# A change to a kernel

A Trainium2 kernel in Tile. Each change is traced through the code before it is run; then its result is given, and at the end why.

## The reference

~~~python
import numpy as np
import jax
import jax.numpy as jnp
def _softmax(x, axis=-1):
    return jax.nn.softmax(x, axis=axis)
def _gelu(x):
    return jax.nn.gelu(x, approximate=True)
def _silu(x):
    return jax.nn.silu(x)
def _sigmoid(x):
    return jax.nn.sigmoid(x)
def _layernorm(x, axis=-1, eps=1e-5):
    m = jnp.mean(x, axis=axis, keepdims=True)
    v = jnp.var(x, axis=axis, keepdims=True)
    return (x - m) / jnp.sqrt(v + eps)
def _scatter_add(tgt, idx, src, axis=0):
    return tgt.at[idx].add(src)
def _segment_sum(src, seg, n):
    return jax.ops.segment_sum(src, seg, n)
kernel_name = 'mk_conv_preact_d2_conv_nhwc384_ae73a3'
def setup_inputs(seed: int = 0):
    np.random.seed(seed)
    _w = jnp.asarray
    def _rec_inputs():
        import jax
        import jax.numpy as jnp
        _gk = jax.random.key(seed)
        x = 7.572e-06 + 1 * jax.random.normal(jax.random.fold_in(_gk, 1), (8, 56, 56, 384), jnp.float32)
        return x
    x = _rec_inputs()
    def _L0_conv_setup():
        import jax, jax.numpy as jnp
        import numpy as np
        B, H, W, C = (8, 56, 56, 384)
        HEADS, K, PAD = (12, 3, 1)
        key = jax.random.key(seed)
        k1, k2, k3, k4 = jax.random.split(key, 4)
        s = 1.0 / np.sqrt(C).astype(np.float32)
        return {'x': jax.random.normal(k1, (B, H, W, C), jnp.float32), 'Wv': jax.random.normal(k2, (C, C), jnp.float32) * s, 'Wa': jax.random.normal(k3, (K ** 4 * HEADS, C), jnp.float32) * s, 'Wo': jax.random.normal(k4, (C, C), jnp.float32) * s}
    _L0_conv_all = _L0_conv_setup()
    _L0_conv_in = {k: v for k, v in _L0_conv_all.items() if k in ('Wv', 'Wa', 'Wo', )}
    del _L0_conv_all
    def _L1_conv_setup():
        import jax, jax.numpy as jnp
        import numpy as np
        DIM = 384
        HEADS = 6
        K = 3
        key = jax.random.key(seed)
        ks = jax.random.split(key, 7)
        B, H, W, C = (16, 56, 56, DIM)
        sc = 1.0 / np.sqrt(C)
        return {'x_map': jax.random.normal(ks[0], (B, H, W, C), dtype=jnp.float32), 'W_attn': jax.random.normal(ks[1], (C, HEADS * K * K), dtype=jnp.float32) * sc, 'b_attn': jax.random.normal(ks[2], (HEADS * K * K,), dtype=jnp.float32) * 0.02, 'W_v': jax.random.normal(ks[3], (C, C), dtype=jnp.float32) * sc, 'b_v': jax.random.normal(ks[4], (C,), dtype=jnp.float32) * 0.02, 'W_proj': jax.random.normal(ks[5], (C, C), dtype=jnp.float32) * sc, 'b_proj': jax.random.normal(ks[6], (C,), dtype=jnp.float32) * 0.02}
    _L1_conv_all = _L1_conv_setup()
    _L1_conv_in = {k: v for k, v in _L1_conv_all.items() if k in ('W_attn', 'b_attn', 'W_v', 'b_v', 'W_proj', 'b_proj', )}
    del _L1_conv_all
    return {
        "x": x,
        "L0_conv_Wv": _L0_conv_in["Wv"],
        "L0_conv_Wa": _L0_conv_in["Wa"],
        "L0_conv_Wo": _L0_conv_in["Wo"],
        "L1_conv_W_attn": _L1_conv_in["W_attn"],
        "L1_conv_b_attn": _L1_conv_in["b_attn"],
        "L1_conv_W_v": _L1_conv_in["W_v"],
        "L1_conv_b_v": _L1_conv_in["b_v"],
        "L1_conv_W_proj": _L1_conv_in["W_proj"],
        "L1_conv_b_proj": _L1_conv_in["b_proj"],
    }
def reference(x, L0_conv_Wv, L0_conv_Wa, L0_conv_Wo, L1_conv_W_attn, L1_conv_b_attn, L1_conv_W_v, L1_conv_b_v, L1_conv_W_proj, L1_conv_b_proj):
    import jax
    import jax.numpy as jnp
    def _L0_conv_ref(x, Wv, Wa, Wo):
        import jax, jax.numpy as jnp
        import numpy as np
        B, H, W, C = (8, 56, 56, 384)
        HEADS, K, PAD = (12, 3, 1)
        b, h, w, c = x.shape
        heads, k, pad = (HEADS, K, PAD)
        d = c // heads
        k2 = k * k
        n = h * w
        v = jnp.einsum('bhwc,oc->bhwo', x, Wv)
        vp = jnp.pad(v, ((0, 0), (pad, pad), (pad, pad), (0, 0)))
        patches = jnp.stack([vp[:, i:i + h, j:j + w] for i in range(k) for j in range(k)], axis=3)
        v_unf = patches.reshape(b, n, k2, heads, d)
        a = jnp.einsum('bhwc,oc->bhwo', x, Wa).reshape(b, n, heads, k2, k2)
        attn = jax.nn.softmax(a * d ** (-0.5), axis=-1)
        out = jnp.einsum('bnhpq,bnqhd->bnphd', attn, v_unf).reshape(b, h, w, k2, c)
        canvas = jnp.zeros((b, h + 2 * pad, w + 2 * pad, c), x.dtype)
        p = 0
        for i in range(k):
            for j in range(k):
                canvas = canvas.at[:, i:i + h, j:j + w].add(out[:, :, :, p])
                p += 1
        y = canvas[:, pad:pad + h, pad:pad + w]
        return jnp.einsum('bhwc,oc->bhwo', y, Wo)
    def _L1_conv_ref(x_map, W_attn, b_attn, W_v, b_v, W_proj, b_proj):
        import jax, jax.numpy as jnp
        import numpy as np
        DIM = 384
        HEADS = 6
        K = 3
        B, H, W, C = x_map.shape
        k, heads = (K, HEADS)
        hd = C // heads
        pad = k // 2
        a = x_map @ W_attn + b_attn
        a = jax.nn.softmax(a.reshape(B, H * W, heads, k * k), axis=-1)
        v = x_map @ W_v + b_v
        vp = jnp.pad(v, ((0, 0), (pad, pad), (pad, pad), (0, 0)))
        patches = jnp.stack([vp[:, i:i + H, j:j + W, :] for i in range(k) for j in range(k)], axis=3)
        patches = patches.reshape(B, H * W, k * k, heads, hd)
        y = jnp.einsum('bpKhd,bphK->bphd', patches, a)
        y = y.reshape(B, H, W, C)
        return y @ W_proj + b_proj
    def _gn(v, G=32, eps=1e-5):
        B_, H_, W_, C_ = v.shape
        g = v.reshape(B_, H_, W_, G, C_ // G)
        m = jnp.mean(g, axis=(1, 2, 4), keepdims=True)
        s = jnp.var(g, axis=(1, 2, 4), keepdims=True)
        return ((g - m) / jnp.sqrt(s + eps)).reshape(v.shape)
    def _ln_c(v, eps=1e-6):
        m = jnp.mean(v, axis=-1, keepdims=True)
        s = jnp.var(v, axis=-1, keepdims=True)
        return (v - m) / jnp.sqrt(s + eps)
    def _ln_t(v, eps=1e-5):
        m = jnp.mean(v, axis=-1, keepdims=True)
        s = jnp.var(v, axis=-1, keepdims=True)
        return (v - m) / jnp.sqrt(s + eps)
    def _to_tokens(v):
        B_, H_, W_, C_ = v.shape
        return v.reshape(B_, H_ * W_, C_)
    def _from_tokens(t, like):
        return t.reshape(like.shape)
    x = x + _L0_conv_ref(_gn(x), L0_conv_Wv, L0_conv_Wa, L0_conv_Wo)
    x = x + _L1_conv_ref(_gn(x), L1_conv_W_attn, L1_conv_b_attn, L1_conv_W_v, L1_conv_b_v, L1_conv_W_proj, L1_conv_b_proj)
    return x
~~~

## The kernel

This version passes the check below. Parts that the changes do not touch are left out, as marked.

~~~python
from contextlib import ExitStack
import concourse.bass as bass
import concourse.tile as tile
from concourse import mybir
from concourse.masks import make_identity
from concourse._compat import with_exitstack
F32 = mybir.dt.float32
AF = mybir.ActivationFunctionType
ALU = mybir.AluOpType
AX = mybir.AxisListType
@with_exitstack
def two_outlook_layers(
    ctx: ExitStack,
    tc: tile.TileContext,
    x: bass.AP,
    wv0: bass.AP,
    wa0: bass.AP,
    wo0: bass.AP,
    wa1: bass.AP,
    ba1: bass.AP,
    wv1: bass.AP,
    bv1: bass.AP,
# ... lines 23 to 25 left out
):
    nc = tc.nc
    B, H, W, C = x.shape
    P = 128
    NCH = C // P
    IMG = 2
    R = IMG * H
    MARGIN = 2
    RT = R + 2 * MARGIN
    SB = 8
    NT = SB * R // P
    OVER = P - R
    NPAIR = B // IMG
    XB = 4
    NBLK = W // XB
    PX = 7
    NPX = W // PX
    T = IMG * H * PX
    G = 32
    GC = C // G
    HEADS0, HEADS1 = 12, 6
    D0, D1 = C // HEADS0, C // HEADS1
    K, K2 = 3, 9
    E0 = 2 * K - 1
    NA0 = HEADS0 * K2 * K2
    NA1 = HEADS1 * K2
    NP0 = NA0 // K
    PH = K * HEADS0
    SCALE0 = D0 ** -0.5
    EPS = 1e-5
    PY0, NPY0, SX0, SY0 = 7, 8, PX + 4, 11
    ROW0 = HEADS0 * PX
    WT = 2 * SX0 - E0
    PY1, NPY1, SX1, SY1 = 8, 7, PX + 2, 10
    ROW1 = HEADS1 * PX
    GROUPS0 = (((0, 4), (0, 4)), ((4, 7), (0, 7)), ((7, 11), (3, 7)))
    GROUPS1 = (((0, 5), (0, 5)), ((5, 10), (3, 8)))
    EP0, FIRST0 = 11, 3
    EP1, FIRST1 = 11, 4
    SLOT0, SLOT1 = EP0 * ROW0, EP1 * ROW1
    LINE0, LINE1 = SX0 * SLOT0 + ROW0, SX1 * SLOT1 + ROW1
    NTAB = 3
    xf = x.rearrange("b y x c -> (b y) x c")
    of = out.rearrange("b y x c -> (b y) x c")
    const = ctx.enter_context(tc.tile_pool(name="const", bufs=1))
    stat = ctx.enter_context(tc.tile_pool(name="stat", bufs=2))
    dram = ctx.enter_context(tc.tile_pool(name="dram", bufs=1, space=bass.MemoryType.DRAM))
    PS = bass.MemoryType.PSUM
    vtab0 = dram.tile([NPX * (R + MARGIN) + MARGIN, SX0, C], F32, name="vtab0")
    ztab0 = [dram.tile([RT + 1, LINE0], F32, name=f"ztab0_{n}") for n in range(NTAB)]
    vtab1 = dram.tile([NPX * (R + MARGIN) + MARGIN, SX1, C], F32, name="vtab1")
    ztab1 = [dram.tile([RT + 1, LINE1], F32, name=f"ztab1_{n}") for n in range(NTAB)]
    lgtab = dram.tile([NPAIR * W * R, NA1], F32, name="lgtab")
    xTs = [dram.tile([P, NCH, W * R], F32, name=f"xT_{pair}") for pair in range(NPAIR)]
    x1s = [dram.tile([NPX, P, NCH, T], F32, name=f"x1_{pair}") for pair in range(NPAIR)]
    def matmul(*args, **kwargs):
        tc.keep_in_program_order(nc.tensor.matmul(*args, **kwargs))
    def transpose(*args, **kwargs):
        tc.keep_in_program_order(nc.tensor.transpose(*args, **kwargs))
    ident = const.tile([P, P], F32, name="ident")
    make_identity(nc, ident)
    shift = const.tile([R, K, R], F32, name="shift")
# ... lines 88 to 97 left out
    PH_ALL = K * HEADS0
    inside = const.tile([R, K, PH_ALL], F32, name="inside")
    nc.gpsimd.memset(inside, 1.0)
    for b in range(IMG):
        for pi, row in ((0, b * H), (2, b * H + H - 1)):
# ... lines 103 to 106 left out
    gmat = const.tile([P, NCH, C], F32, name="gmat")
    with tc.tile_pool(name="setup", bufs=1) as setup, tc.tile_pool(
        name="ps_setup", bufs=2, space=PS
    ) as ps_setup:
        gsel = setup.tile([G, C], F32, name="gsel")
# ... lines 112 to 120 left out
        for i in range(NCH):
            pg = ps_setup.tile([P, C], F32, tag="pg", name=f"pg_{i}")
            matmul(pg, gsel[:, i * P : (i + 1) * P], gsel, start=True, stop=True)
            nc.vector.tensor_scalar_mul(gmat[:, i, :], pg, 1.0 / GC)
    NZERO = (EP0 - E0) * ROW0
    zeros = const.tile([R, NZERO], F32, name="zeros")
    nc.gpsimd.memset(zeros, 0.0)
    def fill(table, first, dims, width):
        src = zeros[: dims[0][1], :width]
        if len(dims) > 1:
            src = src.unsqueeze(1).to_broadcast([dims[0][1], dims[1][1], width])
        tc.keep_in_program_order(
            nc.sync.dma_start(bass.AP(table.tensor, table.offset + first, [*dims, [1, width]]), src)
        )
    def clear_v(table, sx, pad):
        line = sx * C
        part = line // 12
        fill(table, 0, [[(R + MARGIN) * line, NPX + 1], [part, 12 * MARGIN]], part)
        fill(table, MARGIN * line, [[line, R], [C, pad]], C)
        fill(
            table, ((NPX - 1) * (R + MARGIN) + MARGIN) * line + (sx - pad) * C,
            [[line, R], [C, pad]], C,
        )
    def clear_weights(table, line, part, sx, slot, row, first, e, ep):
        fill(table, 0, [[part, MARGIN * line // part]], part)
        fill(table, (MARGIN + R) * line, [[part, (MARGIN + 1) * line // part]], part)
        top = MARGIN * line
        fill(table, top, [[line, R]], first * row)
        fill(table, top + (first + e) * row, [[line, R], [slot, sx]], (ep - e) * row)
    def clears():
        yield 0, lambda: clear_v(vtab0, SX0, 2)
# ... lines 152 to 163 left out
    def row_on_all(src, n, name):
        t = const.tile([P, n], F32, name=name)
        nc.scalar.dma_start(t, src.rearrange("(o n) -> o n", o=1).to_broadcast([P, n]))
        return t
    eps_t = const.tile([P, 1], F32, name="eps_t")
    nc.gpsimd.memset(eps_t, EPS)
    def weight(pool, src, n, name):
        t = pool.tile([P, NCH, n], F32, name=name)
        nc.sync.dma_start(t, src.rearrange("(i p) n -> p i n", p=P))
        return t
    def norm_params(st, name, params, key):
        mv = stat.tile([P, NCH, IMG, 2], F32, tag="mv", name=f"mv_{name}")
        def over_groups(src, what):
            pg = ps.tile([P, NCH, IMG], F32, tag="t", name=f"p{what}_{name}")
            for j in range(NCH):
                for i in range(NCH):
                    matmul(
                        pg[:, j, :], gmat[:, i, j * P : (j + 1) * P], src[:, i, :],
                        start=(i == 0), stop=(i == NCH - 1),
                    )
            g = stat.tile([P, NCH, IMG], F32, tag=what, name=f"{what}_{name}")
            nc.vector.tensor_copy(g, pg)
            return g
        for i in range(NCH):
            for b in range(IMG):
                nc.vector.bn_aggr(mv[:, i, b, :], st[:, i, b, :, :])
        yield
        mean = over_groups(mv[:, :, :, 0], "gmean")
        part = stat.tile([P, NCH, IMG], F32, tag="part", name=f"part_{name}")
        nc.vector.tensor_sub(part, mv[:, :, :, 0], mean)
        nc.vector.tensor_mul(part, part, part)
        nc.vector.tensor_add(part, part, mv[:, :, :, 1])
        yield
        var = over_groups(part, "gvar")
        std = stat.tile([P, NCH, IMG], F32, tag="std", name=f"std_{name}")
        nc.scalar.activation(std, var, AF.Sqrt, bias=eps_t)
        scale = const.tile([P, NCH, IMG], F32, name=f"scale_{name}")
        nc.vector.reciprocal(scale, std)
        bias = const.tile([P, NCH, IMG], F32, name=f"bias_{name}")
        nc.vector.scalar_tensor_tensor(bias, mean, -1.0, scale, ALU.mult, ALU.mult)
        params[key] = scale, bias
        yield
    def project(dst, lhs, w, lo, n):
        for i in range(NCH):
            matmul(
                dst, lhs[:, i], w[:, i, lo : lo + n], start=(i == 0), stop=(i == NCH - 1)
            )
    def patches_of(col, pad):
        for px in range(NPX):
            sx = col - PX * px + pad
            if 0 <= sx < PX + 2 * pad:
                yield px, sx
    def parts_of(tile_no):
        done = OVER * tile_no
        yield 0, tile_no, done, R - done
        yield R - done, tile_no + 1, 0, done + OVER
    def spread(queue, table, width, col, pad, row, v):
        (px, sx), *more = patches_of(col, pad)
        n, rows = 1 + len(more), v.shape[0]
        line = width * C
        first = (px * (R + MARGIN) + MARGIN + row) * line + sx * C
        queue.dma_start(
            bass.AP(
                table.tensor, table.offset + first,
                [[line, rows], [(R + MARGIN) * line - PX * C, n], [1, C]],
            ),
            v.unsqueeze(1).to_broadcast([rows, n, C]),
        )
    def bands(queue, z, table, line, slot, row, top, groups, b, py, npy, sx):
        for (s0, s1), (m0, m1) in groups:
            first = (b * H + top + s0) * line + (m0 - s0) * row
            queue.dma_start(
                z[s0 * sx : s1 * sx, :, m0 * row : m1 * row],
                bass.AP(
                    table.tensor, table.offset + first + bands.at[row],
                    [[slot, (s1 - s0) * sx], [py * line, npy], [1, (m1 - m0) * row]],
                ),
            )
    bands.at = {ROW0: (FIRST0 + E0 - 1) * ROW0, ROW1: (FIRST1 + K - 1) * ROW1}
    class Jobs:
        def __init__(self):
            self.queue = []
        def add(self, due, job):
            self.queue.append((due, job))
        def run(self, step, n):
            while n and self.queue and (step is None or self.queue[0][0] <= step):
                self.queue.pop(0)[1]()
                n -= 1
    ps = ctx.enter_context(tc.tile_pool(name="ps", bufs=1, space=PS))
    NLG, NC = 3, 2
    patch = ctx.enter_context(tc.tile_pool(name="patch", bufs=2))
    zs = [patch.tile([P, NPY0, PY0 * ROW0], F32, name=f"z_{n}", bufs=1) for n in range(2)]
    jobs = Jobs()
# ... lines 257 to 259 left out
    bo_t = const.tile([P, NCH], F32, name="bo1_t")
    nc.scalar.dma_start(bo_t, bo1.rearrange("(i p) -> p i", p=P))
    def patch_tiles(name, b):
        return patch.tile([SX0 * SY0, NPY0, C], F32, tag="vp", name=f"vp_{name}_{b}")
    def projected(name):
        return patch.tile([P, NCH, PX, IMG, H], F32, tag="yT", name=f"yT_{name}", bufs=1)
    def rows_to_patches(vp, table, px, r0, py, npy, sx, sy):
        first = (px * (R + MARGIN) + r0) * sx * C
        nc.sync.dma_start(
            vp,
            bass.AP(
                table.tensor, table.offset + first, [[C, sx * sy], [py * sx * C, npy], [1, C]]
            ),
        )
    HALVES = ((0, 4), (4, PX))
    def project_half(po, w, yT, half, j):
        lo, hi = HALVES[half]
        for i in range(NCH):
            matmul(
                po[:, : (hi - lo) * R],
                w[:, i, j * P : (j + 1) * P],
                yT[:, i, lo:hi].rearrange("p m b y -> p (m b y)"),
                start=(i == 0), stop=(i == NCH - 1),
            )
    def layer0(late, pools):
        late_w = late.enter_context(tc.tile_pool(name="late0", bufs=1))
        io = pools.enter_context(tc.tile_pool(name="io0", bufs=2))
        work = pools.enter_context(tc.tile_pool(name="work0", bufs=2))
        fixed = pools.enter_context(tc.tile_pool(name="fixed0", bufs=1))
        stats, st1s, params, xins, attns, pres, xrs, xts = {}, {}, {}, {}, {}, {}, {}, {}
        def stats_load(pair, blk):
            nm = f"{pair}_{blk}"
            xr = io.tile([P, XB, C], F32, tag="xr", name=f"xr_{nm}")[:R]
            nc.sync.dma_start(xr, xf[pair * R : (pair + 1) * R, blk * XB : (blk + 1) * XB, :])
            xrs[pair, blk] = xr
        def stats_chunk(pair, blk, i, banks):
            nm = f"{pair}_{blk}"
            if blk == 0 and i == 0:
                stats[pair] = stat.tile([P, NCH, IMG, NBLK, 6], F32, tag="st0", name=f"st0_{pair}")
            if i == 0:
                xts[pair, blk] = io.tile([P, NCH, XB, R], F32, tag="xt", name=f"xt_{nm}")
            xr, xt = xrs[pair, blk], xts[pair, blk]
            pt = ps.tile([P, XB, R], F32, tag=banks[0], name=f"pt_{nm}_{i}", bufs=banks[1])
            for j in range(XB):
                transpose(pt[:, j, :], xr[:, j, i * P : (i + 1) * P], ident[:R, :R])
            nc.scalar.copy(xt[:, i], pt)
            for b in range(IMG):
                nc.vector.bn_stats(stats[pair][:, i, b, blk, :], xt[:, i, :, b * H : (b + 1) * H])
            if i == NCH - 1:
                nc.sync.dma_start(
                    xTs[pair][:, :, blk * XB * R : (blk + 1) * XB * R], xt.rearrange("p i m r -> p i (m r)")
                )
                del xrs[pair, blk], xts[pair, blk]
        stats_load(0, 0)
        for blk in range(NBLK):
            if blk + 1 < NBLK:
                stats_load(0, blk + 1)
            for i in range(NCH):
                stats_chunk(0, blk, i, ("lg", NLG))
        for _ in norm_params(stats.pop(0), "0_0", params, 0):
            pass
        NWT = 2
        wts = [fixed.tile([R, E0, WT, HEADS0], F32, name=f"wt0_{n}") for n in range(NWT)]
        for wt in wts:
            nc.vector.memset(wt, 0.0)
        xn = fixed.tile([P, NCH, SB, R], F32, name="xn0")
        wa_t = fixed.tile([P, NCH, NA0], F32, name="wa0_t")
        wn = zs[0].rearrange("p n e -> p (n e)")[:, : NCH * NA0].rearrange("p (i n) -> p i n", i=NCH)
        nc.scalar.dma_start(wn, wa0.rearrange("(i p) n -> p i n", p=P))
        for i in range(NCH):
            for pi in range(K):
                part = slice(pi * NP0, (pi + 1) * NP0)
                nc.gpsimd.tensor_copy(
                    wa_t[:, i, part].rearrange("c (q j h) -> c q j h", q=K2, j=K),
                    wn[:, i, part].rearrange("c (j q h) -> c q j h", j=K, q=K2),
                )
        wv_t = weight(fixed, wv0, C, "wv0_t")
        wo_t = weight(late_w, wo0, C, "wo0_t")
        for z in zs:
            nc.gpsimd.memset(z, 0.0)
        def load(g):
            pair, blk = divmod(g, NBLK)
            xins[g] = io.tile([P, NCH, XB, R], F32, tag="xin", name=f"xin_{g}")
            nc.sync.dma_start(
                xins[g].rearrange("p i m r -> p i (m r)"),
                xTs[pair][:, :, blk * XB * R : (blk + 1) * XB * R],
            )
        def normed(g):
            scale, bias = params[g // NBLK]
            xin, to = xins.pop(g), xn[:, :, g % 2 * XB : (g % 2 + 1) * XB, :]
            for i in range(NCH):
                for b in range(IMG):
                    rows = slice(b * H, (b + 1) * H)
                    nc.scalar.activation(
                        to[:, i, :, rows], xin[:, i, :, rows], AF.Identity,
                        bias=bias[:, i, b : b + 1], scale=scale[:, i, b : b + 1],
                    )
        def attend(pair, c, between):
            nm = f"0_{pair}_{c}"
            lhs = xn[:, :, c % SB, :]
            at = work.tile([R, K, K2, PH], F32, tag="at", name=f"at_{nm}", bufs=4)
            mx = work.tile([R, K, PH], F32, tag="mx", name=f"mx_{nm}")
            for pi in range(K):
                pl = ps.tile([R, K2, PH], F32, tag="lg", name=f"pl_{nm}_{pi}", bufs=NLG)
                project(pl.rearrange("r q a -> r (q a)"), lhs, wa_t, pi * NP0, NP0)
                nc.vector.tensor_reduce(mx[:, pi, :], pl.rearrange("r q a -> r a q"), AX.X, ALU.max)
                nc.vector.tensor_tensor(
                    at[:, pi], pl, mx[:, pi, :].unsqueeze(1).to_broadcast([R, K2, PH]), ALU.subtract
                )
                between()
            nc.scalar.activation(at, at, AF.Exp, scale=SCALE0)
            if c % SB:
                tile_no = c % SB - 1
                tokens = xn.rearrange("p i m r -> p i (m r)")[:, :, tile_no * P : (tile_no + 1) * P]
                pv = ps.tile([P, C], F32, tag="lg", name=f"pv_{nm}", bufs=NLG)
                project(pv, tokens, wv_t, 0, C)
                v = work.tile([P, C], F32, tag="v", name=f"v_{nm}")
                nc.scalar.copy(v, pv)
                for lo, m, row, n in parts_of(tile_no):
                    spread(nc.scalar, vtab0, SX0, c - c % SB + m, 2, row, v[lo : lo + n])
            d4 = work.tile([R, K, 4, PH], F32, tag="d4", name=f"d4_{nm}", bufs=1)
            nc.vector.tensor_add(d4, at[:, :, 0:4], at[:, :, 4:8])
            nc.vector.tensor_add(d4[:, :, 0:2], d4[:, :, 0:2], d4[:, :, 2:4])
            nc.vector.tensor_add(d4[:, :, 0], d4[:, :, 0], d4[:, :, 1])
            den = work.tile([R, K, PH], F32, tag="den", name=f"den_{nm}")
            nc.vector.tensor_add(den, d4[:, :, 0], at[:, :, 8])
            nc.vector.reciprocal(den, den)
            nc.vector.tensor_mul(den, den, inside)
            nc.gpsimd.tensor_tensor(at, at, den.unsqueeze(2).to_broadcast([R, K, K2, PH]), ALU.mult)
            attns[pair, c] = at
        def presum(pair, c):
            pre = work.tile([R, K2, E0, HEADS0], F32, tag="pre", name=f"pre_{pair}_{c}")
            def of(t, f, n):
                a = attns.get((pair, c + t))
                if a is None:
                    return None
                a = a.rearrange("r pi (qi qj) (pj h) -> r (pi qi) qj pj h", qj=K, pj=K)
                return a[:, :, 1 - t, f - 1 - t : f - 1 - t + n, :]
            def put(f, n, *terms):
                dst, terms = pre[:, :, f : f + n, :], [t for t in terms if t is not None]
                if not terms:
                    nc.gpsimd.memset(dst, 0.0)
                elif len(terms) == 1:
                    nc.gpsimd.tensor_copy(dst, terms[0])
                else:
                    nc.gpsimd.tensor_tensor(dst, terms[0], terms[1], ALU.add)
# ... lines 406 to 412 left out
        def fold(pair, c):
            pre = pres.pop((pair, c)).rearrange("r (pi qi) f h -> r pi qi (f h)", qi=K)
            pw = ps.tile([R, E0, E0 * HEADS0], F32, tag="f", name=f"pw_{pair}_{c}")
# ... lines 416 to 424 left out
            for px, sx in patches_of(c, 2):
                lo = SX0 - 1 - sx
                at = sx * SLOT0 + FIRST0 * ROW0
                nc.scalar.dma_start(
                    ztab0[(pair * NPX + px) % NTAB][MARGIN : MARGIN + R, at : at + E0 * ROW0].rearrange("r (e w) -> r e w", e=E0),
                    wt[:, :, lo : lo + PX, :].rearrange("r e m h -> r e (m h)"),
                )
        def fetch_v(pair, px):
            vps[:] = [patch_tiles(f"0_{pair}_{px}", b) for b in range(IMG)]
            for b in range(IMG):
                rows_to_patches(vps[b], vtab0, px, b * H, PY0, NPY0, SX0, SY0)
        vps = []
        def fetch(pair, px, due):
            nm = f"0_{pair}_{px}"
            n_tile = 2
            yT = projected(nm)
            for b in range(IMG):
                z, vp = zs[b], vps[b]
                bands(
                    nc.sync, z, ztab0[(pair * NPX + px) % NTAB], LINE0, SLOT0, ROW0, 0, GROUPS0,
                    b, PY0, NPY0, SX0,
                )
                def contract(t, b=b, z=z, vp=vp):
                    pc = ps.tile([P, NCH, n_tile, PY0, PX], F32, tag="c", name=f"pc_{nm}_{b}_{t}", bufs=NC)
                    for n in range(n_tile):
                        py = t * n_tile + n
                        zp = z[: SX0 * SY0, py].rearrange("s (y m h) -> s y m h", y=PY0, h=HEADS0)
                        for h in range(HEADS0):
                            i, j = divmod(h, P // D0)
                            matmul(
                                pc[j * D0 : (j + 1) * D0, i, n],
                                vp[:, py, h * D0 : (h + 1) * D0],
                                zp[:, :, :, h],
                                start=True, stop=True,
                            )
                    rows_of = slice(t * n_tile * PY0, (t + 1) * n_tile * PY0)
                    nc.scalar.copy(
                        yT[:, :, :, b, rows_of], pc.rearrange("p i n y m -> p i m (n y)")
                    )
                for t in range(0, NPY0 // n_tile, NC):
                    jobs.add(due, lambda t=t, f=contract: [f(t + n) for n in range(NC)])
            if pair == NPAIR - 1 and px == NPX - 1:
                jobs.add(due, clear_bands)
            xres = late_w.tile([P, NCH, T], F32, tag="xres", name=f"xres_{nm}")
            nc.sync.dma_start(xres, xTs[pair][:, :, px * T : (px + 1) * T])
            if px == 0:
                st1s[pair] = stat.tile([P, NCH, IMG, 2 * NPX, 6], F32, tag="st1", name=f"st1_{pair}")
            def project_out(half, j):
                lo, hi = HALVES[half]
                n = (hi - lo) * R
                po = ps.tile([P, 4 * R], F32, tag="o", name=f"po_{nm}_{half}_{j}")
                project_half(po, wo_t, yT, half, j)
                if j == 0:
                    fetch.x1t = late_w.tile([P, NCH, 4, R], F32, tag="x1t", name=f"x1t_{nm}_{half}", bufs=2)
# ... lines 479 to 497 left out
                def params_part(n):
                    if n == 0:
                        making["1"] = norm_params(st1s.pop(pair), f"1_{pair}", params1, pair)
                    next(making["1"])
# ... lines 502 to 505 left out
        def upkeep(step):
            pair, c = divmod(step, W)
            while clearing and clearing[0][0] <= step:
                clearing.pop(0)[1]()
            if pair + 1 < NPAIR:
                blk, i = divmod(c - 3, NCH)
                if 0 <= c and i == 0 and blk < NBLK - 1:
                    stats_load(pair + 1, blk + 1)
                if 3 <= c and blk < NBLK:
                    stats_chunk(pair + 1, blk, i, ("t", 1))
                elif NBLK * NCH + 3 <= c < NBLK * NCH + 6:
                    if c == NBLK * NCH + 3:
                        making["0"] = norm_params(stats.pop(pair + 1), f"0_{pair + 1}", params, pair + 1)
                    next(making["0"])
            g, j = divmod(step + XB + 2, XB)
            if j == 0 and g < NPAIR * NBLK:
                load(g)
            g, j = divmod(step + 2, XB)
            if j == 0 and g < NPAIR * NBLK:
                normed(g)
# ... lines 526 to 528 left out
        LAG = 3
        for step in range(NPAIR * W + LAG):
# ... lines 531 to 547 left out
        def last(due):
            fetch_v(NPAIR - 1, NPX - 1)
            fetch(NPAIR - 1, NPX - 1, due)
        return step + 1, last, late_w
    def clear_bands():
        for z in zs:
            nc.gpsimd.memset(z, 0.0)
        clear_bands.done = True
    clear_bands.done = False
    def layer1(pools, base, last_of_layer0, late_w):
        io = pools.enter_context(tc.tile_pool(name="io1", bufs=2))
        work = pools.enter_context(tc.tile_pool(name="work1", bufs=2))
        fixed = pools.enter_context(tc.tile_pool(name="fixed1", bufs=1))
        x1ts, lgs = {}, {}
        def load(g):
            pair, px = divmod(g, NPX)
            if g % 4 == 3:
                t = late_w.tile([P, NCH, T], F32, tag="xres", name=f"x1t_{g}")
            else:
                t = io.tile([P, NCH, T], F32, tag="x1t", name=f"x1t_{g}", bufs=3)
            nc.sync.dma_start(t, x1s[pair][px])
            x1ts[g] = t.rearrange("p i (m r) -> p i m r", m=PX)
        def normed(g, m0, m1):
            scale, bias = params1[g // NPX]
            first = g * PX
# ... lines 573 to 586 left out
        NC1 = NA1 + C
        wc_t = fixed.tile([P, NCH, NC1], F32, name="wc1_t")
        nc.sync.dma_start(wc_t[:, :, :NA1], wa1.rearrange("(i p) n -> p i n", p=P))
        nc.sync.dma_start(wc_t[:, :, NA1:], wv1.rearrange("(i p) n -> p i n", p=P))
        xns = [fixed.tile([P, NCH, SB, R], F32, name=f"xn1_{n}") for n in range(2)]
        normed(0, 0, PX)
        wo_t = weight(fixed, wo1, C, "wo1_t")
        NW = SX1 * K * ROW1
        wzs = [fixed.tile([R, NW + PX + 1], F32, name=f"wz1_{n}") for n in range(2)]
        NZ = 4
# ... lines 597 to 602 left out
        def attend(g, m):
            col = g * PX + m
            if col % SB == 0:
                return
            tile_no = col % SB - 1
            tokens = xns[col // SB % 2].rearrange("p i m r -> p i (m r)")
            tokens = tokens[:, :, tile_no * P : (tile_no + 1) * P]
            pa = ps.tile([P, NC1], F32, tag="lg", name=f"pa_1_{col}", bufs=NLG)
            project(pa, tokens, wc_t, 0, NC1)
            nc.vector.tensor_add(staged[-1][1][:, len(staged[-1][0])], pa[:, :NA1], ba_t)
            staged[-1][0].append(col // SB * NT + tile_no)
            v = work.tile([P, C], F32, tag="v", name=f"v_1_{col}", bufs=5)
            nc.vector.tensor_add(v, pa[:, NA1:], bv_t)
            for lo, n_col, row, n in parts_of(tile_no):
                c = col - col % SB + n_col
                spread(nc.scalar, vtab1, SX1, c % W, 1, row, v[lo : lo + n])
        def stage(g):
            t = work.tile([P, NT, NA1], F32, tag="lgt", name=f"lgt_{g}")
            staged.append(([], t))
        def regroup(g):
            tiles, t = staged.pop(0)
            n = len(tiles)
            nc.scalar.dma_start(
                bass.AP(
                    lgtab.tensor, lgtab.offset + tiles[0] * P * NA1,
                    [[NA1, P], [P * NA1, n], [1, NA1]],
                ),
                t[:, :n],
            )
            lgs[g] = work.tile([R, PX, K2, HEADS1], F32, tag="at", name=f"at_1_{g}")
            nc.scalar.dma_start(
                lgs[g].rearrange("r m k h -> r m (k h)"),
                bass.AP(
                    lgtab.tensor, lgtab.offset + g * T * NA1, [[NA1, R], [R * NA1, PX], [1, NA1]]
                ),
            )
        staged = []
        def weigh(g):
            at = lgs[g]
            heads_last = [R, PX, K2, HEADS1]
            mx = work.tile([R, PX, HEADS1], F32, tag="mx", name=f"mx1_{g}")
            nc.vector.tensor_reduce(mx, at.rearrange("r x k h -> r x h k"), AX.X, ALU.max)
            nc.vector.tensor_tensor(at, at, mx.unsqueeze(2).to_broadcast(heads_last), ALU.subtract)
            nc.scalar.activation(at, at, AF.Exp)
            den = work.tile([R, PX, HEADS1], F32, tag="den", name=f"den1_{g}")
            nc.vector.tensor_reduce(den, at.rearrange("r x k h -> r x h k"), AX.X, ALU.add)
            nc.vector.reciprocal(den, den)
            nc.gpsimd.tensor_tensor(at, at, den.unsqueeze(2).to_broadcast(heads_last), ALU.mult)
        def move(g):
            at = lgs.pop(g)
            pw = ps.tile([R, K, PX, K, HEADS1], F32, tag="f", name=f"pw1_{g}")
# ... lines 654 to 675 left out
        def fetch(g, due):
            pair, px = divmod(g, NPX)
            n_tile = 2
            yT = projected(f"1_{g}")
            x1t = x1ts.pop(g)
            vps = [patch_tiles(f"1_{g}", b)[: SX1 * SY1, :NPY1] for b in range(IMG)]
            for b in range(IMG):
                rows_to_patches(vps[b], vtab1, px, b * H + MARGIN - 1, PY1, NPY1, SX1, SY1)
            for b in range(IMG):
                z, vp = zs1[(g * IMG + b) % NZ], vps[b]
                bands(
                    nc.sync, z, ztab1[g % NTAB], LINE1, SLOT1, ROW1, MARGIN - 1, GROUPS1,
                    b, PY1, NPY1, SX1,
                )
                def contract(t, b=b, z=z, vp=vp):
                    lo, hi = t * n_tile, min(NPY1, (t + 1) * n_tile)
                    pc = ps.tile([P, NCH, n_tile, PY1, PX], F32, tag="c", name=f"pc1_{g}_{b}_{t}", bufs=NC)
                    for py in range(lo, hi):
                        zp = z[:, py].rearrange("s (y h m) -> s y h m", y=PY1, h=HEADS1)
                        for h in range(HEADS1):
                            i, j = divmod(h, P // D1)
                            matmul(
                                pc[j * D1 : (j + 1) * D1, i, py - lo],
                                vp[:, py, h * D1 : (h + 1) * D1],
                                zp[:, :, h, :],
                                start=True, stop=True,
                            )
                    nc.scalar.copy(
                        yT[:, :, :, b, lo * PY1 : hi * PY1],
                        pc[:, :, : hi - lo].rearrange("p i n y m -> p i m (n y)"),
                    )
# ... lines 707 to 709 left out
            def project_out(half, j):
                lo, hi = HALVES[half]
                n = (hi - lo) * R
                po = ps.tile([P, 4 * R], F32, tag="of"[(half * NCH + j) % 2], name=f"po1_{g}_{half}_{j}")
                project_half(po, wo_t, yT, half, j)
                res = x1t[:, j, lo:hi].rearrange("p m r -> p (m r)")
                nc.vector.scalar_tensor_tensor(
                    res, po[:, :n], bo_t[:, j : j + 1], res, ALU.add, ALU.add
                )
            def turn(m):
                half = m // 4
                lo, hi = HALVES[half]
                if m == lo:
                    fetch.ot = io.tile([R, 4, C], F32, tag="ot", name=f"ot_{g}_{half}")
                pt = ps.tile([R, C], F32, tag="t", name=f"pt1_{g}_{m}")
                for i in range(NCH):
                    transpose(pt[:, i * P : (i + 1) * P], x1t[:, i, m, :], ident)
                nc.scalar.copy(fetch.ot[:, m - lo, :], pt)
                if m == hi - 1:
                    nc.sync.dma_start(
                        of[pair * R : (pair + 1) * R, px * PX + lo : px * PX + hi, :],
                        fetch.ot[:, : hi - lo],
                    )
            out, back = project_out, turn
# ... lines 734 to 742 left out
        NG = NPAIR * NPX
        stage(0)
        for step in range(NG * PX + 4):
            g, m = divmod(step, PX)
            jobs.run(base + step, 1)
            if step == 1:
                last_of_layer0(base + step + 5)
            if step == 4:
                for wz in wzs:
                    nc.vector.memset(wz, 0.0)
            if g < NG:
                attend(g, m)
            if g and m == 0:
# ... lines 756 to 779 left out
def kernel(**inputs):
# ... lines 781 to 784 left out
    C = a["x"].shape[-1]
# ... lines 786 to 800 left out
    for name, v in sent.items():
        v = np.ascontiguousarray(v)
        arrays[f"in_{name}"] = v
        args.append(
            nc.dram_tensor(f"in_{name}", v.shape, mybir.dt.from_np(v.dtype), kind="ExternalInput").ap()
        )
    args.append(nc.dram_tensor("out_0", a["x"].shape, F32, kind="ExternalOutput").ap())
# ... lines 808 to 812 left out
~~~

## The check

Each version is built for the chip and then run in the instruction-level simulator with its race detector on. The run must end, and the outputs must be finite and agree with the reference within bounds. A version can fail by a data race, a semaphore race, a deadlock, NaN or inf, wrong values, a read of memory that it has not written, or a refusal by the build. The simulator fills memory that was never written with NaN and refuses most reads of bytes that still belong to an earlier tile. Tile gives a tile its slot at its first write; tiles of one tag take their slots in the order in which the code first writes them, while other ready work may be reordered; a deadlock over slots is found when the kernel is built.

## Change 1, to the kernel above

~~~diff
--- before.py
+++ after.py
@@ -32,6 +32,7 @@
     R = IMG * H
     MARGIN = 2
     RT = R + 2 * MARGIN
+    GAP = MARGIN + 1
     SB = 8
     NT = SB * R // P
     OVER = P - R
@@ -50,6 +51,7 @@
     NA0 = HEADS0 * K2 * K2
     NA1 = HEADS1 * K2
     NP0 = NA0 // K
+    NL = NP0 - K * HEADS0
     PH = K * HEADS0
     SCALE0 = D0 ** -0.5
     EPS = 1e-5
@@ -58,8 +60,8 @@
     WT = 2 * SX0 - E0
     PY1, NPY1, SX1, SY1 = 8, 7, PX + 2, 10
     ROW1 = HEADS1 * PX
-    GROUPS0 = (((0, 4), (0, 4)), ((4, 7), (0, 7)), ((7, 11), (3, 7)))
-    GROUPS1 = (((0, 5), (0, 5)), ((5, 10), (3, 8)))
+    GROUPS0 = (((0, 48), (0, 5)), ((48, 80), (0, 7)), ((80, P), (3, 7)))
+    GROUPS1 = (((0, 45), (0, 5)), ((45, 90), (3, 8)))
     EP0, FIRST0 = 11, 3
     EP1, FIRST1 = 11, 4
     SLOT0, SLOT1 = EP0 * ROW0, EP1 * ROW1
@@ -71,9 +73,9 @@
     stat = ctx.enter_context(tc.tile_pool(name="stat", bufs=2))
     dram = ctx.enter_context(tc.tile_pool(name="dram", bufs=1, space=bass.MemoryType.DRAM))
     PS = bass.MemoryType.PSUM
-    vtab0 = dram.tile([NPX * (R + MARGIN) + MARGIN, SX0, C], F32, name="vtab0")
+    vtab0 = dram.tile([NPX * (R + GAP) + GAP, SX0, C], F32, name="vtab0")
     ztab0 = [dram.tile([RT + 1, LINE0], F32, name=f"ztab0_{n}") for n in range(NTAB)]
-    vtab1 = dram.tile([NPX * (R + MARGIN) + MARGIN, SX1, C], F32, name="vtab1")
+    vtab1 = dram.tile([NPX * (R + GAP) + GAP, SX1, C], F32, name="vtab1")
     ztab1 = [dram.tile([RT + 1, LINE1], F32, name=f"ztab1_{n}") for n in range(NTAB)]
     lgtab = dram.tile([NPAIR * W * R, NA1], F32, name="lgtab")
     xTs = [dram.tile([P, NCH, W * R], F32, name=f"xT_{pair}") for pair in range(NPAIR)]
@@ -135,10 +137,10 @@
     def clear_v(table, sx, pad):
         line = sx * C
         part = line // 12
-        fill(table, 0, [[(R + MARGIN) * line, NPX + 1], [part, 12 * MARGIN]], part)
-        fill(table, MARGIN * line, [[line, R], [C, pad]], C)
+        fill(table, 0, [[(R + GAP) * line, NPX + 1], [part, 12 * GAP]], part)
+        fill(table, GAP * line, [[line, R], [C, pad]], C)
         fill(
-            table, ((NPX - 1) * (R + MARGIN) + MARGIN) * line + (sx - pad) * C,
+            table, ((NPX - 1) * (R + GAP) + GAP) * line + (sx - pad) * C,
             [[line, R], [C, pad]], C,
         )
     def clear_weights(table, line, part, sx, slot, row, first, e, ep):
@@ -221,22 +223,22 @@
         (px, sx), *more = patches_of(col, pad)
         n, rows = 1 + len(more), v.shape[0]
         line = width * C
-        first = (px * (R + MARGIN) + MARGIN + row) * line + sx * C
+        first = (px * (R + GAP) + GAP + row) * line + sx * C
         queue.dma_start(
             bass.AP(
                 table.tensor, table.offset + first,
-                [[line, rows], [(R + MARGIN) * line - PX * C, n], [1, C]],
+                [[line, rows], [(R + GAP) * line - PX * C, n], [1, C]],
             ),
             v.unsqueeze(1).to_broadcast([rows, n, C]),
         )
-    def bands(queue, z, table, line, slot, row, top, groups, b, py, npy, sx):
+    def bands(queue, z, table, line, slot, row, top, groups, b, py, npy):
         for (s0, s1), (m0, m1) in groups:
-            first = (b * H + top + s0) * line + (m0 - s0) * row
+            first = (b * H + top) * line + s0 * slot + m0 * row
             queue.dma_start(
-                z[s0 * sx : s1 * sx, :, m0 * row : m1 * row],
+                z[s0:s1, :, m0 * row : m1 * row],
                 bass.AP(
                     table.tensor, table.offset + first + bands.at[row],
-                    [[slot, (s1 - s0) * sx], [py * line, npy], [1, (m1 - m0) * row]],
+                    [[slot, s1 - s0], [py * line, npy], [1, (m1 - m0) * row]],
                 ),
             )
     bands.at = {ROW0: (FIRST0 + E0 - 1) * ROW0, ROW1: (FIRST1 + K - 1) * ROW1}
@@ -250,7 +252,13 @@
                 self.queue.pop(0)[1]()
                 n -= 1
     ps = ctx.enter_context(tc.tile_pool(name="ps", bufs=1, space=PS))
-    NLG, NC = 3, 2
+    NC = 2
+    NBANK, BANK = 3, 512
+    banks = [ps.tile([P, BANK], F32, name=f"bank_{n}") for n in range(NBANK)]
+    def bank(rows, lo, hi, of=NBANK):
+        bank.turn = (bank.turn + 1) % of
+        return banks[bank.turn][:rows, lo:hi]
+    bank.turn = 0
     patch = ctx.enter_context(tc.tile_pool(name="patch", bufs=2))
     zs = [patch.tile([P, NPY0, PY0 * ROW0], F32, name=f"z_{n}", bufs=1) for n in range(2)]
     jobs = Jobs()
@@ -260,15 +268,15 @@
     bo_t = const.tile([P, NCH], F32, name="bo1_t")
     nc.scalar.dma_start(bo_t, bo1.rearrange("(i p) -> p i", p=P))
     def patch_tiles(name, b):
-        return patch.tile([SX0 * SY0, NPY0, C], F32, tag="vp", name=f"vp_{name}_{b}")
+        return patch.tile([P, NPY0, C], F32, tag="vp", name=f"vp_{name}_{b}")
     def projected(name):
         return patch.tile([P, NCH, PX, IMG, H], F32, tag="yT", name=f"yT_{name}", bufs=1)
-    def rows_to_patches(vp, table, px, r0, py, npy, sx, sy):
-        first = (px * (R + MARGIN) + r0) * sx * C
+    def rows_to_patches(vp, table, px, r0, py, npy, sx):
+        first = (px * (R + GAP) + GAP - MARGIN + r0) * sx * C
         nc.sync.dma_start(
             vp,
             bass.AP(
-                table.tensor, table.offset + first, [[C, sx * sy], [py * sx * C, npy], [1, C]]
+                table.tensor, table.offset + first, [[C, vp.shape[0]], [py * sx * C, npy], [1, C]]
             ),
         )
     HALVES = ((0, 4), (4, PX))
@@ -292,14 +300,17 @@
             xr = io.tile([P, XB, C], F32, tag="xr", name=f"xr_{nm}")[:R]
             nc.sync.dma_start(xr, xf[pair * R : (pair + 1) * R, blk * XB : (blk + 1) * XB, :])
             xrs[pair, blk] = xr
-        def stats_chunk(pair, blk, i, banks):
+        def stats_chunk(pair, blk, i, alone):
             nm = f"{pair}_{blk}"
             if blk == 0 and i == 0:
                 stats[pair] = stat.tile([P, NCH, IMG, NBLK, 6], F32, tag="st0", name=f"st0_{pair}")
             if i == 0:
                 xts[pair, blk] = io.tile([P, NCH, XB, R], F32, tag="xt", name=f"xt_{nm}")
             xr, xt = xrs[pair, blk], xts[pair, blk]
-            pt = ps.tile([P, XB, R], F32, tag=banks[0], name=f"pt_{nm}_{i}", bufs=banks[1])
+            if alone:
+                pt = bank(P, 0, XB * R).rearrange("p (m r) -> p m r", m=XB)
+            else:
+                pt = ps.tile([P, XB, R], F32, tag="t", name=f"pt_{nm}_{i}")
             for j in range(XB):
                 transpose(pt[:, j, :], xr[:, j, i * P : (i + 1) * P], ident[:R, :R])
             nc.scalar.copy(xt[:, i], pt)
@@ -315,7 +326,7 @@
             if blk + 1 < NBLK:
                 stats_load(0, blk + 1)
             for i in range(NCH):
-                stats_chunk(0, blk, i, ("lg", NLG))
+                stats_chunk(0, blk, i, True)
         for _ in norm_params(stats.pop(0), "0_0", params, 0):
             pass
         NWT = 2
@@ -323,16 +334,20 @@
         for wt in wts:
             nc.vector.memset(wt, 0.0)
         xn = fixed.tile([P, NCH, SB, R], F32, name="xn0")
-        wa_t = fixed.tile([P, NCH, NA0], F32, name="wa0_t")
+        wa_t = fixed.tile([P, NCH, K * NL], F32, name="wa0_t")
         wn = zs[0].rearrange("p n e -> p (n e)")[:, : NCH * NA0].rearrange("p (i n) -> p i n", i=NCH)
         nc.scalar.dma_start(wn, wa0.rearrange("(i p) n -> p i n", p=P))
         for i in range(NCH):
             for pi in range(K):
-                part = slice(pi * NP0, (pi + 1) * NP0)
-                nc.gpsimd.tensor_copy(
-                    wa_t[:, i, part].rearrange("c (q j h) -> c q j h", q=K2, j=K),
-                    wn[:, i, part].rearrange("c (j q h) -> c q j h", j=K, q=K2),
-                )
+                natural = wn[:, i, pi * NP0 : (pi + 1) * NP0].rearrange("c (j q h) -> c q j h", j=K, q=K2)
+                nc.gpsimd.tensor_tensor(
+                    wa_t[:, i, pi * NL : (pi + 1) * NL].rearrange("c (q j h) -> c q j h", q=K2 - 1, j=K),
+                    natural[:, : K2 - 1],
+                    natural[:, K2 - 1 :].to_broadcast([P, K2 - 1, K, HEADS0]),
+                    ALU.subtract,
+                )
+        for t in banks:
+            nc.vector.memset(t[:, BANK - NP0 + NL :], 0.0)
         wv_t = weight(fixed, wv0, C, "wv0_t")
         wo_t = weight(late_w, wo0, C, "wo0_t")
         for z in zs:
@@ -360,8 +375,9 @@
             at = work.tile([R, K, K2, PH], F32, tag="at", name=f"at_{nm}", bufs=4)
             mx = work.tile([R, K, PH], F32, tag="mx", name=f"mx_{nm}")
             for pi in range(K):
-                pl = ps.tile([R, K2, PH], F32, tag="lg", name=f"pl_{nm}_{pi}", bufs=NLG)
-                project(pl.rearrange("r q a -> r (q a)"), lhs, wa_t, pi * NP0, NP0)
+                pl = bank(R, BANK - NP0, BANK)
+                project(pl[:, :NL], lhs, wa_t, pi * NL, NL)
+                pl = pl.rearrange("r (q a) -> r q a", q=K2)
                 nc.vector.tensor_reduce(mx[:, pi, :], pl.rearrange("r q a -> r a q"), AX.X, ALU.max)
                 nc.vector.tensor_tensor(
                     at[:, pi], pl, mx[:, pi, :].unsqueeze(1).to_broadcast([R, K2, PH]), ALU.subtract
@@ -371,7 +387,7 @@
             if c % SB:
                 tile_no = c % SB - 1
                 tokens = xn.rearrange("p i m r -> p i (m r)")[:, :, tile_no * P : (tile_no + 1) * P]
-                pv = ps.tile([P, C], F32, tag="lg", name=f"pv_{nm}", bufs=NLG)
+                pv = bank(P, 0, C)
                 project(pv, tokens, wv_t, 0, C)
                 v = work.tile([P, C], F32, tag="v", name=f"v_{nm}")
                 nc.scalar.copy(v, pv)
@@ -432,7 +448,7 @@
         def fetch_v(pair, px):
             vps[:] = [patch_tiles(f"0_{pair}_{px}", b) for b in range(IMG)]
             for b in range(IMG):
-                rows_to_patches(vps[b], vtab0, px, b * H, PY0, NPY0, SX0, SY0)
+                rows_to_patches(vps[b], vtab0, px, b * H, PY0, NPY0, SX0)
         vps = []
         def fetch(pair, px, due):
             nm = f"0_{pair}_{px}"
@@ -442,7 +458,7 @@
                 z, vp = zs[b], vps[b]
                 bands(
                     nc.sync, z, ztab0[(pair * NPX + px) % NTAB], LINE0, SLOT0, ROW0, 0, GROUPS0,
-                    b, PY0, NPY0, SX0,
+                    b, PY0, NPY0,
                 )
                 def contract(t, b=b, z=z, vp=vp):
                     pc = ps.tile([P, NCH, n_tile, PY0, PX], F32, tag="c", name=f"pc_{nm}_{b}_{t}", bufs=NC)
@@ -453,7 +469,7 @@
                             i, j = divmod(h, P // D0)
                             matmul(
                                 pc[j * D0 : (j + 1) * D0, i, n],
-                                vp[:, py, h * D0 : (h + 1) * D0],
+                                vp[: SX0 * SY0, py, h * D0 : (h + 1) * D0],
                                 zp[:, :, :, h],
                                 start=True, stop=True,
                             )
@@ -512,7 +528,7 @@
                 if 0 <= c and i == 0 and blk < NBLK - 1:
                     stats_load(pair + 1, blk + 1)
                 if 3 <= c and blk < NBLK:
-                    stats_chunk(pair + 1, blk, i, ("t", 1))
+                    stats_chunk(pair + 1, blk, i, False)
                 elif NBLK * NCH + 3 <= c < NBLK * NCH + 6:
                     if c == NBLK * NCH + 3:
                         making["0"] = norm_params(stats.pop(pair + 1), f"0_{pair + 1}", params, pair + 1)
@@ -607,7 +623,7 @@
             tile_no = col % SB - 1
             tokens = xns[col // SB % 2].rearrange("p i m r -> p i (m r)")
             tokens = tokens[:, :, tile_no * P : (tile_no + 1) * P]
-            pa = ps.tile([P, NC1], F32, tag="lg", name=f"pa_1_{col}", bufs=NLG)
+            pa = bank(P, 0, NC1, 2)
             project(pa, tokens, wc_t, 0, NC1)
             nc.vector.tensor_add(staged[-1][1][:, len(staged[-1][0])], pa[:, :NA1], ba_t)
             staged[-1][0].append(col // SB * NT + tile_no)
@@ -630,7 +646,7 @@
                 t[:, :n],
             )
             lgs[g] = work.tile([R, PX, K2, HEADS1], F32, tag="at", name=f"at_1_{g}")
-            nc.scalar.dma_start(
+            nc.sync.dma_start(
                 lgs[g].rearrange("r m k h -> r m (k h)"),
                 bass.AP(
                     lgtab.tensor, lgtab.offset + g * T * NA1, [[NA1, R], [R * NA1, PX], [1, NA1]]
@@ -680,12 +696,12 @@
             x1t = x1ts.pop(g)
             vps = [patch_tiles(f"1_{g}", b)[: SX1 * SY1, :NPY1] for b in range(IMG)]
             for b in range(IMG):
-                rows_to_patches(vps[b], vtab1, px, b * H + MARGIN - 1, PY1, NPY1, SX1, SY1)
+                rows_to_patches(vps[b], vtab1, px, b * H + MARGIN - 1, PY1, NPY1, SX1)
             for b in range(IMG):
                 z, vp = zs1[(g * IMG + b) % NZ], vps[b]
                 bands(
                     nc.sync, z, ztab1[g % NTAB], LINE1, SLOT1, ROW1, MARGIN - 1, GROUPS1,
-                    b, PY1, NPY1, SX1,
+                    b, PY1, NPY1,
                 )
                 def contract(t, b=b, z=z, vp=vp):
                     lo, hi = t * n_tile, min(NPY1, (t + 1) * n_tile)
@@ -721,7 +737,7 @@
                 lo, hi = HALVES[half]
                 if m == lo:
                     fetch.ot = io.tile([R, 4, C], F32, tag="ot", name=f"ot_{g}_{half}")
-                pt = ps.tile([R, C], F32, tag="t", name=f"pt1_{g}_{m}")
+                pt = banks[-1][:R, :C] if m % 2 else ps.tile([R, C], F32, tag="t", name=f"pt1_{g}_{m}")
                 for i in range(NCH):
                     transpose(pt[:, i * P : (i + 1) * P], x1t[:, i, m, :], ident)
                 nc.scalar.copy(fetch.ot[:, m - lo, :], pt)
@@ -745,11 +761,11 @@
         for step in range(NG * PX + 4):
             g, m = divmod(step, PX)
             jobs.run(base + step, 1)
-            if step == 1:
+            if step == 0:
                 last_of_layer0(base + step + 5)
             if step == 4:
                 for wz in wzs:
-                    nc.vector.memset(wz, 0.0)
+                    nc.gpsimd.memset(wz, 0.0)
             if g < NG:
                 attend(g, m)
             if g and m == 0:
~~~

### Trace

1. The hunks, in order:
   - Constants `GAP = 3` and `NL = 324 - 36 = 288`.
   - `GROUPS0`/`GROUPS1` become partition ranges.
   - `vtab0`, `vtab1`, `clear_v`, `spread` use `GAP`.
   - `bands` drops `sx` and addresses by slot.
   - PSUM tag `lg` (3 bufs) becomes three fixed tiles `bank_0..2` handed out by `bank()`.
   - `patch_tiles` has 128 partitions, and `rows_to_patches` takes its count from `vp`.
   - `stats_chunk` takes `alone`.
   - `wa_t` holds 8 differences per softmax, and bank tails are zeroed.
   - `attend` (both layers) and `pv` use `bank`.
   - Layer 0's `contract` slices `vp` to 121 partitions.
   - The `lgs` load moves to `nc.sync`.
   - `turn` uses `banks[-1]` on odd `m`.
   - `last_of_layer0` moves to step 0.
   - The `wz` memset moves to `nc.gpsimd`.

2. PSUM space. Before: `lg` 3, `f` 1, `c` 2, `o` 1, `t` 1, giving 8 banks. After: three tiles of 512 fp32 (2048 bytes, one bank each) plus the same 5, again 8. The tiles carry separate names without a tag, in the form that already keeps both `zs` alive together. The sum fits.

3. Weight difference. `natural` is `[128, 9, 3, 12]`. Eight rows minus `natural[:, 8:]`, a size-one dim broadcast to 8, give `[128, 8, 3, 12]` = 288 columns, matching the target slice. Both inputs are SBUF, so GpSimd is legal. The later `nc.gpsimd.memset(z, 0.0)` overwrites `wn` after that read in program order, and Tile tracks it. Softmax does not change when logit 8 is subtracted from all nine, so logit 8 must read as zero.

4. Does that zero survive? `pl` is columns 188..511. The matmul writes `pl[:, :288]`, columns 188..475, and the memset wrote 476..511 (36 columns) on all 128 partitions. Other users: `pt` 0..447, `pv` 0..383, `pa` 0..437, `turn` 0..383. None reaches 476. A `start=True` matmul covers the whole bank with its bit clear, but the Trainium skill's PSUM page says bits are cleared and data kept, so the zeros stay readable by VectorE. The fp32 memset is a legal VectorE write. `q` = 9 by `a` = 36 restores the old `[R, K2, PH]` order.

5. Is each bank column written before it is read? Columns 448..475 are untouched by stats, but each `project` writes them before its `pl` read. The memset precedes every `attend` in code. Reuse of a bank is ordered by Tile's tracking of one persistent tile, same-bank pairs of engines included. The three matmuls of a group are issued consecutively under `keep_in_program_order`, so no second group opens inside one.

6. Layer 1: `bank(P, 0, NC1, 2)` cycles through banks 0 and 1, and odd `turn` takes bank 2. `(bank.turn + 1) % 2` works from any old value. 54 + 384 = 438 columns fit. The parameter `of` shadows the output only inside `bank`.

7. `GAP`. Blocks are 115 lines, total 8*115+3 = 923. The first clear starts at 115*k for k = 0..8 and covers 36 parts = 3 lines; the last covers 920..922. Its source width is 352 or 288, below `NZERO` = 504. The side clears and `spread` use the same origin, and the `more` step (115 lines minus 7 slots) lands in the next block at `sx - 7`.

8. Patch reads in layer 0: 128 slots = 11 lines and 7 slots, starting at local line 1 + b*56 + 7*py. The last start is 1+56+49 = 106, so the read ends in local line 117, gap line 2 of the next block; for px 7 that is 805+117 = 922, inside 923. Middle case b=0, py=7: start 50, end line 61, which is image 1 data of the same block. It lies among rows that the b=1 read of the same patch also needs. Layer 1 reads 90 slots from line 2 + b*56, the old place relative to the data. In bounds and written.

9. `bands`. Since `line = 11*slot + row`, p = 11s + x gives p*slot = s*line - s*row + x*slot, the old address. The offset within a slot is e = m - s + 7; real weights sit at 3..7.
   - Group 0..47: s=0..3 plus s=4, x=0..3; m 0..4. The corner s=0, m=4 gives e=11, which is position 0 of the next slot, or the extra row of the line at x=10. The pad clear writes 6 rows from position 8, so it covers 8..13, both of those included. Zero.
   - Group 48..79: s=4..7, m 0..6, e from 0 to 9. Covers every needed m.
   - Group 80..127: s=7 needs m≥3, s=10 needs 6. Tail s=11 starts at e=-1, the previous slot's pad.

10. Bounds of that tail: b=1, py=7 gives line 56+49+11 = 116, and the net offset there is -11 rows + 6 slots + up to 14 rows, still inside line 116. The table has 117 lines; the bottom clear writes 114..116. Partitions 121..127 are loaded but `z[: SX0 * SY0]` and `vp[: SX0 * SY0]` drop them. Elements not loaded keep the memset zeros. `GROUPS1` is the old grouping times 9.

11. The `lgs` load on sync reads `lgtab` written by a scalar-queue DMA. Different queues give no order, but Tile inserts the semaphore for the DRAM tile, as between `spread` (scalar) and `rows_to_patches` (sync). The slot of tag `at` is freed by `move`, which does not depend on this new load for an earlier `g`. The GpSimd memset of `wz` is on SBUF and legal.

12. Step 0 for `last_of_layer0`. Its `bands` writes persistent `zs`; a still queued `contract` of px 6 would then read px 7's data. Each fetch queues 2 contract jobs per image, 4 in all. Layer 1 now runs one job (step 0) instead of three before `last`. Whether three or more have run inside layer 0's loop rests on its step body, which is left out, including the due of that fetch and the jobs run per step. `base` is 227, after the loop's `LAG`, so all folds are emitted in any case. This point stays open without a printed fault.

13. Forecast. Addresses, bank columns, zero tails and clears all close. The riskiest new access that can be followed is the read of bank columns 476..511, closed by `nc.vector.memset(t[:, BANK - NP0 + NL :], 0.0)` and by every other user ending below 448. The residual doubt is the earlier last fetch, which would give wrong values if px 6 contracts were still queued. A pass is the likelier outcome.

Verdict before the run: it passes the check (chance of passing: 75 in 100).

### Result

The version passed the check. It also gave the right result on a Trainium2 chip.

## Why change 1 passed

A near version produced NaN or inf:

~~~text
NonfiniteError: vtab0_63 has 384 nan elements, 0.09765625%
~~~

From that version to this one:

~~~diff
--- before.py
+++ after.py
@@ -33,4 +33,5 @@
     MARGIN = 2
     RT = R + 2 * MARGIN
+    GAP = MARGIN + 1
     SB = 8
     NT = SB * R // P
@@ -73,7 +74,7 @@
     dram = ctx.enter_context(tc.tile_pool(name="dram", bufs=1, space=bass.MemoryType.DRAM))
     PS = bass.MemoryType.PSUM
-    vtab0 = dram.tile([NPX * (R + MARGIN) + MARGIN + 1, SX0, C], F32, name="vtab0")
+    vtab0 = dram.tile([NPX * (R + GAP) + GAP, SX0, C], F32, name="vtab0")
     ztab0 = [dram.tile([RT + 1, LINE0], F32, name=f"ztab0_{n}") for n in range(NTAB)]
-    vtab1 = dram.tile([NPX * (R + MARGIN) + MARGIN, SX1, C], F32, name="vtab1")
+    vtab1 = dram.tile([NPX * (R + GAP) + GAP, SX1, C], F32, name="vtab1")
     ztab1 = [dram.tile([RT + 1, LINE1], F32, name=f"ztab1_{n}") for n in range(NTAB)]
     lgtab = dram.tile([NPAIR * W * R, NA1], F32, name="lgtab")
@@ -137,11 +138,8 @@
         line = sx * C
         part = line // 12
-        fill(table, 0, [[(R + MARGIN) * line, NPX + 1], [part, 12 * MARGIN]], part)
-        rows = table.shape[0] - NPX * (R + MARGIN) - MARGIN
-        if rows:
-            fill(table, (table.shape[0] - rows) * line, [[part, 12 * rows]], part)
-        fill(table, MARGIN * line, [[line, R], [C, pad]], C)
+        fill(table, 0, [[(R + GAP) * line, NPX + 1], [part, 12 * GAP]], part)
+        fill(table, GAP * line, [[line, R], [C, pad]], C)
         fill(
-            table, ((NPX - 1) * (R + MARGIN) + MARGIN) * line + (sx - pad) * C,
+            table, ((NPX - 1) * (R + GAP) + GAP) * line + (sx - pad) * C,
             [[line, R], [C, pad]], C,
         )
@@ -226,9 +224,9 @@
         n, rows = 1 + len(more), v.shape[0]
         line = width * C
-        first = (px * (R + MARGIN) + MARGIN + row) * line + sx * C
+        first = (px * (R + GAP) + GAP + row) * line + sx * C
         queue.dma_start(
             bass.AP(
                 table.tensor, table.offset + first,
-                [[line, rows], [(R + MARGIN) * line - PX * C, n], [1, C]],
+                [[line, rows], [(R + GAP) * line - PX * C, n], [1, C]],
             ),
             v.unsqueeze(1).to_broadcast([rows, n, C]),
@@ -275,5 +273,5 @@
         return patch.tile([P, NCH, PX, IMG, H], F32, tag="yT", name=f"yT_{name}", bufs=1)
     def rows_to_patches(vp, table, px, r0, py, npy, sx):
-        first = (px * (R + MARGIN) + r0) * sx * C
+        first = (px * (R + GAP) + GAP - MARGIN + r0) * sx * C
         nc.sync.dma_start(
             vp,
~~~

The likeliest break was the widened read of `vtab0`: `vp` now takes 128 slots, which is 11 lines of 11 slots plus 7.

In the near version a block is R + MARGIN = 114 lines. The b=1, py=7 read starts at local line 56 + 49 = 105, and its last 7 slots fall in local line 116. The next block's margin is 114 and 115, so 116 is that block's first data row. Its slots 0..6 hold columns 7px+5 to 7px+11, while this patch itself needs columns only up to 7px+8. So the read can meet slots that `spread` has not yet filled.

The message fits: 384 elements are one slot of C, and 384 / 0.0009765625 = 393216 = 128 × 8 × 384, one whole `vp`. Likely the slot is the last column; the message names neither px nor column. The near version's extra line protected only the last block.

With `GAP = MARGIN + 1` the read starts at 1 + 105 = 106 and ends in local line 117. The next data starts at 118, and `fill(table, 0, [[(R + GAP) * line, NPX + 1], [part, 12 * GAP]], part)` zeroes 115..117. The rule, from the check and the message: a read of unwritten memory counts even where `vp[: SX0 * SY0]` later drops partitions 121..127.

The trace in hindsight. The forecast was right. Step 8 decided it, with step 7: the read "ends in local line 117, gap line 2 of the next block", and the cleared gap is lines 115..117, so no block's tail reaches data not yet written. Step 13 named the bank columns 476..511 as the riskiest access; the near run points to the `vtab0` tail instead.

Step 12 rests on left-out lines of the layer 0 loop: four contract jobs are queued, and whether three had already run was open. The pass settles that doubt for values. Step 11's remark on `move` also rests on left-out lines.

To carry over. When a DMA read from a block table is widened past the partitions that are used, compute the block and line of its last slots for inner blocks as well as the last, and check that they are written before that read.
